# A change to a kernel

A Trainium2 kernel in raw Bass. Each change is traced through the code before it is run; then its result is given, and at the end why.

## The inputs

The reference program's inputs, by name, type and shape:

~~~text
x: float32 [8, 100, 256]
ctx_512: float32 [8, 361, 128]
L0_attn_Wk: float32 [256, 256]
L0_attn_bk: float32 [256]
L0_attn_Wv: float32 [256, 1024]
L0_attn_bv: float32 [1024]
L0_attn_Wf: float32 [1024, 256]
L0_attn_bf: float32 [256]
L0_xattn_Wq: float32 [256, 256]
L0_xattn_bq: float32 [256]
L0_xattn_Wk: float32 [128, 256]
L0_xattn_bk: float32 [256]
L0_xattn_Wv: float32 [128, 256]
L0_xattn_bv: float32 [256]
L0_ffn_W_shared: float32 [256, 256]
L0_ffn_b_shared: float32 [256]
L0_ffn_W_experts: float32 [8, 256, 256]
L0_ffn_b_experts: float32 [8, 256]
L0_ffn_W_router: float32 [8, 256]
L0_ffn_b_router: float32 [8]
L1_attn_w_qkv: float32 [768, 256]
L1_attn_w_proj: float32 [256, 256]
L1_attn_b_proj: float32 [256]
L1_xattn_Wq: float32 [256, 256]
L1_xattn_bq: float32 [256]
L1_xattn_Wk: float32 [128, 256]
L1_xattn_bk: float32 [256]
L1_xattn_Wv: float32 [128, 256]
L1_xattn_bv: float32 [256]
L1_xattn_Wo: float32 [256, 256]
L1_xattn_bo: float32 [256]
L1_ffn_centroids: float32 [8, 256]
L1_ffn_routing_bias: float32 [8]
L1_ffn_Wfc_r: float32 [8, 1024, 256]
L1_ffn_Wproj_r: float32 [8, 256, 1024]
L1_ffn_Wfc_sh: float32 [2, 1024, 256]
L1_ffn_Wproj_sh: float32 [2, 256, 1024]
L2_attn_w_qkv: float32 [256, 768]
L2_attn_b_qkv: float32 [768]
L2_attn_w_proj: float32 [256, 256]
L2_attn_b_proj: float32 [256]
L2_xattn_Wq: float32 [256, 1024]
L2_xattn_Wk: float32 [128, 1024]
L2_xattn_Wv: float32 [128, 1024]
L2_xattn_Wo: float32 [1024, 256]
L2_xattn_bo: float32 [256]
L2_ffn_w1_w: float32 [1024, 256]
L2_ffn_w1_s: float32 [1024]
L2_ffn_w2_w: float32 [1024, 256]
L2_ffn_w2_s: float32 [1024]
L2_ffn_h1_w: float32 [1024, 1024]
L2_ffn_h1_s: float32 [1024]
L2_ffn_h2_w: float32 [1024, 1024]
L2_ffn_h2_s: float32 [1024]
L2_ffn_w3_w: float32 [256, 1024]
L2_ffn_w3_s: float32 [256]
L3_attn_Wq: float32 [256, 256]
L3_attn_Wk: float32 [256, 64]
L3_attn_Wv: float32 [256, 64]
L3_attn_Wo: float32 [256, 256]
L3_xattn_Wq: float32 [256, 256]
L3_xattn_Wkv: float32 [512, 128]
L3_xattn_Wo: float32 [256, 256]
L3_ffn_gru_w_ih: float32 [3072, 256]
L3_ffn_gru_w_hh: float32 [3072, 1024]
L3_ffn_expr_w: float32 [1024, 256]
L3_ffn_ctx_w: float32 [1024, 256]
L3_ffn_ctx_b: float32 [1024]
L3_ffn_gate_w: float32 [8, 512, 256]
L3_ffn_up_w: float32 [8, 512, 256]
L3_ffn_down_w: float32 [8, 256, 512]
L3_ffn_shared_gate_w: float32 [512, 256]
L3_ffn_shared_up_w: float32 [512, 256]
L3_ffn_shared_down_w: float32 [256, 512]
~~~

## The kernel

This version passes the check below. Parts that the changes do not touch are left out, as marked.

~~~python
from contextlib import ExitStack, contextmanager
import numpy as np
import concourse.bass as bass
from concourse import mybir
F32 = mybir.dt.float32
I32 = mybir.dt.int32
ACT = mybir.ActivationFunctionType
ALU = mybir.AluOpType
AX = mybir.AxisListType.X
B, S, D, E = 8, 100, 256, 8
T = B * S
P = 128
C = D // P
NK, KR, KC = 361, 121, 3
# ... lines 15 to 22 left out
HALF = T // 2
LAP = 10
LAPS = S // LAP
ROWS = LAP * B
TILES = -(-T // P)
# ... lines 28 to 56 left out
AT_PAIRS = 15300
# ... lines 58 to 62 left out
AT_WIH = 37024
# ... lines 64 to 74 left out
PAIR_TILES = (T * 2 + E * (P - 1)) // P
TWO_HALVES = [(0, 0), (1, 0), (0, 1), (1, 1)] + [(f, half) for f in range(2, 8) for half in range(2)]
class Count:
    def __init__(self, eng, sems):
        self.eng, self.sems = eng, sems
        self.before, self.now = dict(d_evac=2, a_evac=2), {}
        self.lap, self.per, self.parity = None, {}, {"d": 0, "a": 0}
    def add(self, key, n=1):
        self.now[key] = self.now.get(key, 0) + n
        return self.now[key]
    def got(self, key):
        return self.now.get(key, 0)
    def value(self, key, n):
        value = self.before.get(key, 0) + n
        assert value > 0, (key, value)
        if self.lap is not None and self.per.get(key, 0):
            return self.lap * self.per[key] + value
        return value
    def wait(self, key, n):
        self.eng.wait_ge(self.sems[key], self.value(key, n))
    def next(self, key, n=1):
        self.wait(key, self.add(key, n))
    @contextmanager
    def laps(self, laps, per):
# ... lines 99 to 105 left out
        assert not wrong, (wrong, self.now)
        for key, n in per.items():
            self.before[key] = self.before.get(key, 0) + laps * n
        self.now, self.lap, self.per = {}, None, {}
def build(nc, dram, out):
    with ExitStack() as ctx:
        def sb(name, shape):
            return ctx.enter_context(nc.sbuf_tensor(name, shape, F32))
        def scratch(name, shape):
            return nc.dram_tensor(name, shape, F32, kind="Internal").ap()
        X = sb("X", [S, B * D])
        XN = sb("XN", [S, B * D])
        XNT = sb("XNT", [P, C, T])
        const = sb("const_sb", [P, CONST_N])
        arena = sb("arena", [P, ARENA])
        stats = sb("stats", [S, B, 8])
# ... lines 122 to 127 stand in the diff
        causalT = sb("causalT", [S, S])
        peak = sb("peak", [S, 8])
        peaks2 = sb("peaks2", [S, 3, 4, 2])
        rbias = sb("rbias", [S, E])
        banks = ctx.enter_context(nc.psum_tensor("banks", [P, 8, 512], F32))
# ... lines 133 to 139 left out
        pair_vals = scratch("pair_vals", (2 * T + 1, D))
        pair_rows = scratch("pair_rows", (PAIR_TILES * P, D))
        pair_outs = scratch("pair_outs", (PAIR_TILES * P, D))
# ... lines 143 to 164 left out
        def block_of(at_, *dims):
            n_ = int(np.prod(dims))
            names_ = "abc"[:len(dims)]
            a = arena[:, at_:at_ + n_]
# ... lines 169 to 178 stand in the diff
        pair_x = block_of(AT_PAIRS, 3, D)
        pair_xT = block_of(AT_PAIRS + 768, 2, C, P)
        pair_h = block_of(AT_PAIRS + 1280, 2, 8, P)
        pair_y = block_of(AT_PAIRS + 3328, 2, D)
# ... lines 183 to 192 left out
        rows_i = arena[0:S, at_sort + 444:at_sort + 460].bitcast(I32)
        tiles_c = arena[0:1, at_sort + 460:at_sort + 652].rearrange("p (t e) -> p t e", e=E)
        tiles_f = arena[0:1, at_sort + 652:at_sort + 676]
        tiles_i = arena[0:1, at_sort + 676:at_sort + 700].bitcast(I32)
        pair_back = arena[0:S, AT_W12:AT_W12 + 16 * D].rearrange("p (b k d) -> p b k d", b=B, k=2)
        assert at_sort + 772 <= AT_WORK
# ... lines 199 to 243 left out
        row_ids = row_src_flat.bitcast(I32).rearrange("p (k w) -> p k w", k=2)[:, :, D]
# ... lines 245 to 251 left out
        rows_il = lap_block(ROWS, 2).bitcast(I32)
        tops_l = lap_block(ROWS, 2 * LAPS).rearrange("p (c k) -> p c k", c=LAPS)
        r_inv = lap_block(ROWS, LAPS * E).rearrange("p (c e) -> p c e", c=LAPS)
# ... lines 255 to 261 left out
        tiles_pl = lap_block(1, 24 * E).rearrange("p (t e) -> p t e", e=E)
        tiles_fl = lap_block(1, 4 * 24).rearrange("p (k t) -> p k t", k=4)
# ... lines 264 to 272 stand in the diff
        def room(n, start=None):
            nonlocal at
# ... lines 275 to 334 left out
        assert at <= AT_WORK2, at
# ... lines 336 to 341 left out
        assert at <= ARENA, at
# ... lines 343 to 345 left out
        assert 7168 <= at - B * NKP and at <= AT_WC, at
        names = (
# ... lines 348 to 354 stand in the diff
            "l_zero", "l_sorted", "l_held", "l_up0", "l_up1", "l_up2", "l_down0", "l_down1", "l_down2", "l_shared",
            "l_px0", "l_px1", "l_px2", "l_py0", "l_py1", "l_back0", "l_back1", "l_back2", "l_back3",
            "l_const", "l_scales", "l_x", "l_xb", "l_wv", "l_wf", "l_wa", "l_wb", "l_wc", "l_rb", "l_w2", "l_s0", "l_s1",
            "l_s2", "l_s3", "l_w3", "l_gru", "l_cw", "l_h0", "l_h1", "l_gu", "l_dn", "l_ew", "l_seen", "l_expr", "l_pad",
            "o_turn", "l_out")
        sem = {name: ctx.enter_context(nc.semaphore(name)) for name in names}
        block = ctx.enter_context(nc.Block())
        RING = {"d": 4, "a": 6}
        MARK = {}
        UNIT = {}
        def load_of(stage, t):
            return 16 * (stage * sum(k % 3 == t % 3 for k in range(PAIR_TILES + 1)) + t // 3 + 1)
        def rows_of(stage, t, ring):
            return 16 * (stage * sum(k % ring == t % ring for k in range(PAIR_TILES)) + t // ring + 1)
        def kind_of(ph, i):
            return KINDS[ph][i // B] if 0 <= i < B * len(KINDS[ph]) else None
        def before(table, ph, i, own=0):
# ... lines 372 to 404 left out
        EXACT = ((0, 121), (121, 241), (241, 361))
# ... lines 406 to 416 left out
        def _(pe):
            n = Count(pe, sem)
            def open_unit(ring):
                n.wait(ring + "_evac", n.got(ring + "_evac") - 1)
# ... lines 421 to 423 left out
            def evacuated(ring, unit=None):
                n.wait(ring + "_evac", n.got(ring + "_evac") if unit is None else unit)
            def full(ring, last):
                last.then_inc(sem[ring + "_full"], 1)
# ... lines 428 to 443 left out
            def wait(name, value):
                if passed.get(name, 0) < value:
                    pe.wait_ge(sem[name], value)
                    passed[name] = value
            opened, ring, held = [0, 0], [1], []
# ... lines 449 to 457 left out
            def need(*key):
                _, _, evac, value = unit_of(key)
                wait(evac, value)
# ... lines 461 to 770 left out
            def wide_step(ph, i, r, e):
                p = 8 * (i - B) + 2 * r + e
                at_ = lambda p_: (B + p_ // 8, p_ % 8)
                if 0 <= p + 2 < 8 * B:
# ... lines 775 to 778 left out
                    for jj in range(2):
                        rows = slice(64 * jj, 64 * jj + 64)
# ... lines 781 to 911 left out
            def all_features(ring, parts, half):
                u, k = open_unit(ring)
                for i, (w, x) in enumerate(parts):
                    last = nc.tensor.matmul(u[:, 0:HALF], w, x[:, half * HALF:(half + 1) * HALF],
                                            start=i == 0, stop=i == len(parts) - 1)
                full(ring, last)
                return k
# ... lines 919 to 921 left out
            def router_rows(ring, batches):
                w = cent[:, :].rearrange("p (k e) -> p k e", k=C)
                u, _ = open_unit(ring)
                for n_, b in enumerate(batches):
                    for kk in range(C):
                        last = nc.tensor.matmul(u[0:S, n_ * E:(n_ + 1) * E], XNT[:, kk, columns_of(b)], w[:, kk, :],
                                                start=kk == 0, stop=kk == C - 1)
                full(ring, last)
            def features(w, units):
                for i in units:
                    k = all_features("a", [(w[:, kk, i // 2 * P:i // 2 * P + P], XNT[:, kk, :]) for kk in range(C)], i % 2)
# ... lines 933 to 942 left out
                full("d", last)
            def turn_pairs(stage, t):
# ... lines 945 to 960 stand in the diff
                    u, k = open_unit("a")
                    for q in range(4):
# ... lines 963 to 967 left out
                MARK["up0"].append(n.value("a_full", k))
                return k
            def pairs_down(t, k):
                evacuated("a", k)
                pe.wait_ge(sem["l_down%d" % (t % 3)], load_of(0, t))
# ... lines 973 to 976 left out
                MARK["down0"].append(n.value("d_full", k))
            for name in ("up0", "down0", "up1", "down1"):
                MARK[name] = []
# ... lines 980 to 1007 left out
            pe.wait_ge(sem["l_up%d" % shared_slot], load_of(0, PAIR_TILES))
            features(up_w[shared_slot], range(16))
            evacuated("a")
            pe.wait_ge(sem["l_down%d" % shared_slot], load_of(0, PAIR_TILES))
# ... lines 1012 to 1039 left out
            def token_products(i, w, units):
                rows = min(P, T - i * P)
                for q in range(units):
                    ring = "ad"[q % 2]
# ... lines 1044 to 1052 left out
            pe.wait_ge(sem["zeroed"], 1)
# ... lines 1054 to 1075 left out
            def rank_lap(lap, bank):
# ... lines 1077 to 1079 left out
                nc.tensor.matmul(banks[0:ROWS, bank, E:2 * E], ones[0:ROWS, 0:ROWS], chosen_l, start=True, stop=True, skip_group_check=True
                                 ).then_inc(sem["ranked"], 1)
# ... lines 1082 to 1100 left out
            def penalty_sum():
                pe.wait_ge(sem["pen_in"], 1)
                nc.tensor.matmul(banks[0:S, 3, 0:1], ones[0:ROWS, 0:S], pen[0:ROWS, 8:9], start=True, stop=True).then_inc(sem["pen_full"], 1)
            def gated_up(t):
                pairs_ready(1, t)
                for u_, ring in enumerate("ad"):
                    u, k = open_unit(ring)
                    for f in range(4):
                        for kk in range(C):
                            last = nc.tensor.matmul(u[:, f * P:f * P + P], gate_up_w[t % 3][:, u_, kk, f * P:f * P + P], pair_xT[:, t % 2, kk, :],
                                                    start=kk == 0, stop=kk == C - 1, skip_group_check=True)
                    full(ring, last)
                MARK["up1"].append(n.value("d_full", k))
                return k
            def gated_down(t, k):
                evacuated("d", k)
                pe.wait_ge(sem["l_down%d" % (t % 3)], load_of(1, t))
                u, k = open_unit("d")
                for f in range(4):
                    last = nc.tensor.matmul(u[:, 0:D], pair_h[:, t % 2, f, :], small_down_w[t % 3][:, f, :], start=f == 0, stop=f == 3)
# ... lines 1121 to 1142 stand in the diff
                if t + 1 < PAIR_TILES:
                    turn_pairs(1, t + 1)
                if t < PAIR_TILES:
                    ups.append(gated_up(t))
                if t == 11:
# ... lines 1148 to 1154 stand in the diff
            def take():
                n.next("a_full")
                bank = RING["a"] + n.parity["a"]
                n.parity["a"] ^= 1
                n.add("a_evac")
                return banks[:, bank, :]
            def evac(dst, rows, cols, func=ACT.Copy, scale=1.0):
                nc.scalar.activation(dst, like(dst, take()[0:rows, 0:cols]), func, scale=scale).then_inc(sem["a_evac"], 1)
# ... lines 1163 to 1166 left out
            def evacuate(dst, rows, cols, *key, func=ACT.Copy, bias=0.0, scale=1.0):
                u, evac_ = taken(*key)
                nc.scalar.activation(dst, u[0:rows, 0:cols], func, bias=bias, scale=scale).then_inc(sem[evac_], 1)
            def group_work(ph, i, r):
                qA = mem[ph].get("qA")
                for s, kind in enumerate(KINDS[ph]):
                    for g in range(2):
                        at_, four = i - group_slot(ph, s, g), columns_of(4 * g, 4)
                        soon = is_soon(ph, s)
                        if (at_, r) == (0, 1):
                            for kk in range(C):
                                evacuate(XNT[:, kk, four], P, 4 * S, ph, "xT", s, g, kk)
# ... lines 1179 to 1220 left out
                if (i, r) == next_at(ph):
                    for kk in range(C):
                        u, evac_ = taken(ph, "xT", len(KINDS[ph]), 0, kk)
                        nc.scalar.activation(XNT[:, kk, 0:4 * S], u[:, 0:4 * S], ACT.Copy).then_inc(sem[evac_], 1)
# ... lines 1225 to 1235 left out
            def values_of(ph, i, half):
                lo, hi, rows = ((0, 2, 120), (2, 3, KR))[half]
# ... lines 1238 to 1246 left out
            def exponentials(ph, i, t):
# ... lines 1248 to 1259 left out
                elif kind == "whole":
                    nc.scalar.activation(pT[0:121, 0:S], banks[0:121, 4, 0:S], ACT.Copy)
                    nc.scalar.activation(pT[0:120, S:KC * S], banks[0:120, 4, S:KC * S], ACT.Copy).then_inc(sem["t_free"], 1)
                else:
                    nc.scalar.activation(pT[0:S, 0:S], banks[0:S, 4, 0:S], ACT.Copy).then_inc(sem["t_free"], 1)
# ... lines 1265 to 1269 left out
            def wide_step(ph, i, r, e):
# ... lines 1271 to 1281 left out
                if 0 <= p < 8 * B:
# ... lines 1283 to 1285 left out
                    nc.scalar.activation(pTw[0:120, p % 2, 0, S:KC * S], banks[0:120, 4, S:KC * S], ACT.Copy).then_inc(sem["t_free"], 1)
# ... lines 1287 to 1377 left out
            gated = n.got("d_evac")
            for q, (f, half) in enumerate(TWO_HALVES):
                if q == 2:
                    turned_rest()
                if q >= 2:
                    n.wait("d_evac", gated + q - 1)
                u = take()
                nc.scalar.activation(silu2[:, q % 2, :], u[:, 0:HALF], ACT.Silu, scale=s2[:, 0, f:f + 1]
                                     ).then_inc(sem["a_evac"], 1)
            for i in range(16):
                dst = h1T if i < 8 else h0T
                for half in range(2):
                    u = take()
                    nc.scalar.activation(dst[:, i % 8, half * HALF:(half + 1) * HALF], u[:, 0:HALF], ACT.Gelu,
                                         scale=s2[:, 2 + i // 8, i % 8:i % 8 + 1]).then_inc(sem["a_evac"], 1)
            n.add("d_evac", 16 + 8)
            stream("C")
            for b in range(4, B):
                evac(XNT[:, :, columns_of(b)], P, 2 * S)
            for i in range(DRAINED, 2 * TILES):
                rows = min(P, T - i % TILES * P)
                act.wait_ge(sem["xw%d" % (i % 2)], stored(i - 2))
                for q in (0, 2, 4) if i < TILES else (0,):
                    evac(xw_out[0:rows, i % 2, 512 * q:512 * q + 512], rows, 512)
            n.add("d_evac", 1 + 4 * TILES - 3 * DRAINED)
            nc.scalar.preload_act_table(ACT.Sigmoid)
            with act.Fori(0, S // 2) as t:
                for i in range(2):
                    for c in range(2):
                        k = 2 * i + c + 1
                        us = slice(c * P, (c + 1) * P)
                        act.wait_ge(sem["pre"], 4 * t + k)
                        nc.scalar.activation(rz[:, c, :], pre[:, c, :], ACT.Sigmoid).then_inc(sem["rz_done"], 1)
# ... lines 1411 to 1422 stand in the diff
                evac(pair_h[:, t % 2, 4:8, :].rearrange("p f t -> p (f t)"), P, 512, ACT.Silu)
                if t == 7:
# ... lines 1425 to 1431 left out
        def _(dve):
# ... lines 1433 to 1453 left out
            def take():
                n.next("d_full")
                bank = RING["d"] + n.parity["d"]
                n.parity["d"] ^= 1
                n.add("d_evac")
                return banks[:, bank, :]
            def emptied(last):
                last.then_inc(sem["d_evac"], 1)
            def own():
                n.wait("d_evac", n.got("d_evac"))
            def kernel_rows(u, chunks, width=S):
                return u[:, 0:chunks * width].rearrange("p (k s) -> p k s", k=chunks)
            def evac(dst, rows, cols):
                emptied(nc.vector.tensor_copy(dst, like(dst, take()[0:rows, 0:cols])))
# ... lines 1468 to 1521 left out
            def statistics(b):
                step(nc.vector.bn_stats(stats[:, b, 0:6], X[:, b * D:(b + 1) * D]))
                step(nc.vector.bn_aggr(stats[:, b, 6:8], stats[:, b, 0:6]))
                if b % 4 >= 2:
                    some = slice(b - 2, b + 1) if b % 4 == 2 else slice(b, b + 1)
# ... lines 1527 to 1557 left out
            def tops_of(ph, i, c):
                kind, tops = kind_of(ph, i), mem[ph]["tops"]
                dve.wait_ge(sem["sc_full"], before(ROUNDS, ph, i, c + 1))
                if kind in ("first", "band", "causal"):
                    rows = banks[0:S, 0:4, 0:4 * S].rearrange("p j (c k) -> p j c k", c=4)
# ... lines 1563 to 1565 left out
                    nc.vector.tensor_reduce(dst, rows, AX, ALU.max, negate=True).then_inc(sem["sc_free"], 1)
# ... lines 1567 to 1582 left out
            def mask_rows(ph, i, t):
                dve.wait_ge(sem["t_full"], before(TILES_OF, ph, i, t + 1))
                rows = banks[0:S, 4:6, 0:4 * S].rearrange("p j (c q) -> p j c q", c=4)
                table = cst("window")[0:S, :] if kind_of(ph, i) == "band" else causalT[:, :]
                over = table.unsqueeze(1).unsqueeze(1).to_broadcast([S, 2, 4, S])
                nc.vector.tensor_tensor(rows, rows, over, ALU.add).then_inc(sem["t_masked"], 1)
# ... lines 1589 to 1624 left out
            def values_of(ph, i, half):
# ... lines 1626 to 1628 left out
                for m_, c in enumerate(((0, 1), (2,))[half]):
                    rows = (EXACT[c][1] - EXACT[c][0]) if whole else 120 if c < 2 else KR
# ... lines 1631 to 1659 left out
            def wide_step(ph, i, r, e):
# ... lines 1661 to 1681 left out
                if 0 <= p + 8 < 8 * B and v_ < 6:
                    c, half = v_ // 2, v_ % 2
                    u_, evac_ = taken(ph, "vW", j, v_)
                    rows = EXACT[c][1] - EXACT[c][0]
                    nc.vector.tensor_copy(vW[0:rows, j % 2, c, 512 * half:512 * half + 512], u_[0:rows, :]).then_inc(sem[evac_], 1)
            def stream(ph):
                for i in range(-3, items_of(ph) + 2):
# ... lines 1689 to 1694 left out
                    for r in range(4):
# ... lines 1696 to 1732 left out
                        for m in early_units(i, r) if ph == "A" and i < 40 else ():
                            u, evac_ = taken("A", "shared", m)
                            nc.vector.tensor_copy(early_h[:, m, :], u[:, 0:HALF]).then_inc(sem[evac_], 1)
# ... lines 1736 to 1750 left out
            nc.vector.memset(stats[:, :, :], 0.0).then_inc(sem["d_evac"], 2)
            nc.vector.memset(small[:, :, :, :], 0.0).then_inc(sem["a_evac"], 2)
# ... lines 1753 to 1821 left out
            def shared_rows(then=None, batches=range(B)):
                for b in batches:
                    xs = X[:, b * D:(b + 1) * D]
                    emptied(nc.vector.tensor_tensor(xs, xs, take()[0:S, 0:D], ALU.add))
                    if then is not None:
                        own()
                        then(b)
                own()
            def pair_tiles(stage, between=lambda t: None):
                def turned(t):
                    dve.wait_ge(sem["xt_full"], stage * PAIR_TILES + t + 1)
                    nc.vector.tensor_copy(pair_xT[:, t % 2].rearrange("p k t -> p (k t)"), banks[:, t % 2, 0:D]).then_inc(sem["xt_evac"], 1)
                turned(0)
                for t in range(PAIR_TILES + 1):
# ... lines 1836 to 1841 left out
                    if t >= 1:
                        k = t - 1
                        u = take()
                        if k >= 2:
                            dve.wait_ge(sem["l_p%s%d" % ("yv"[stage], k % 2)], rows_of(0, k - 2, 2))
# ... lines 1847 to 1868 left out
            n.wait("a_evac", n.got("a_evac"))
            step(nc.vector.tensor_tensor(small[:, 15], small[:, 14], rbias[:, :].unsqueeze(1).to_broadcast([S, B, E]), ALU.add))
            n.wait("d_evac", n.got("d_evac"))
# ... lines 1872 to 1908 left out
            n.wait("a_evac", n.got("a_evac"))
# ... lines 1910 to 1912 left out
            nc.vector.tensor_scalar(mean[:, :, :], mean[:, :, :], 1.0 / S, None, ALU.mult).then_inc(sem["zeroed"], 1)
            for i in range(DRAINED, 2 * TILES):
                rows = min(P, T - i % TILES * P)
# ... lines 1916 to 1956 left out
            def dots_of(k, chunk, at_):
                into = prod[:, at_, :]
                if k < 3:
                    x, y = ((expr, expr), (expr, seen), (seen, seen))[k]
                    last = nc.vector.tensor_tensor(into, x, y, ALU.mult)
                    if k == 1:
                        last.then_inc(sem["expr_used"], 1)
# ... lines 1964 to 2037 left out
            def lap_placed(lap, bank):
                dve.wait_ge(sem["ranked"], lap)
# ... lines 2040 to 2057 left out
            with dve.Fori(1, LAPS) as lap:
                chunk = bass.ds(lap - 1, 1)
                for k in range(LAP):
# ... lines 2061 to 2082 left out
                    if k == 7:
# ... lines 2084 to 2086 left out
                        nc.vector.memset(idle[:, 0:1], 0.0).then_inc(sem["seen_used"], 1)
# ... lines 2088 to 2090 left out
                    if k == 9:
                        dve.wait_ge(sem["l_expr"], 160 * lap + 160)
                        dots_of(0, bass.ds(lap, 1), 1)
                settled()
            last_lap = slice(LAPS - 1, LAPS)
# ... lines 2096 to 2116 stand in the diff
            step(nc.vector.tensor_tensor(square_l, count.unsqueeze(2).to_broadcast([1, E, E]), steps_l.unsqueeze(1).to_broadcast([1, E, E]), ALU.is_gt))
            step(nc.vector.tensor_reduce(tiles, square_l, AX, ALU.add))
# ... lines 2119 to 2127 left out
            step(nc.vector.scalar_tensor_tensor(region, expert, float(CAP // P), tile_no_l, ALU.mult, ALU.add))
            step(nc.vector.tensor_tensor(region, region, passed, ALU.subtract))
# ... lines 2130 to 2137 stand in the diff
            t7 = tabs.rearrange("p c e -> p (c e)")
            def penalty(t):
# ... lines 2140 to 2144 left out
                if t == 5:
# ... lines 2146 to 2151 left out
                    step(nc.vector.tensor_tensor(g4, g4, r_inv.unsqueeze(3).to_broadcast([ROWS, LAPS, E, E]), ALU.mult))
                if t == 6:
                    step(nc.vector.tensor_tensor(g4, g4, r_inv.unsqueeze(2).to_broadcast([ROWS, LAPS, E, E]), ALU.mult))
# ... lines 2155 to 2157 left out
                if t == 9:
# ... lines 2159 to 2161 left out
                    step(nc.vector.tensor_tensor(gr, gr, t7.unsqueeze(2).to_broadcast([ROWS, LAPS * E, E]), ALU.mult))
                if t == 10:
                    step(nc.vector.tensor_tensor(gsq, gram, gram, ALU.mult))
                    nc.vector.tensor_reduce(pen[0:ROWS, 8:9], gsq.rearrange("p c q -> p (c q)"), AX, ALU.add).then_inc(sem["pen_in"], 1)
                if t == 13:
                    dve.wait_ge(sem["pen_full"], 1)
                    dve.wait_ge(sem["l_tops"], 32)
# ... lines 2169 to 2172 left out
                if t == 17:
                    col = lambda i: small[:, i, :, 0:1]
                    n.next("gate_e")
# ... lines 2176 to 2184 stand in the diff
            steps = [0]
            def step(ins):
# ... lines 2187 to 2189 left out
            def norm_group(ph, s, g):
                for part, (lo, hi) in enumerate(((4 * g, 4 * g + 3), (4 * g + 3, 4 * g + 4))):
# ... lines 2192 to 2214 left out
            def gather(stage):
                for i in range(2):
                    pool.wait_ge(sem["l_py%d" % i], rows_of(stage, PAIR_TILES - 2 + i, 2))
# ... lines 2218 to 2269 left out
            nc.gpsimd.memset(idle_g[:, :], 0.0).then_inc(sem["set_done"], 1)
            for g in range(2):
# ... lines 2272 to 2288 stand in the diff
            def load(dst, name, s, n=16):
                sp.dma_start(dst, dram[name]).then_inc(sem[s], n)
# ... lines 2291 to 2325 left out
            for b in range(B):
                _, _, evac_, value = unit_of(("A", "pv", 3 * B + b))
                sp.wait_ge(sem[evac_], value)
                sp.dma_start(turned_rows[b], XNT[:, :, columns_of(b)]).then_inc(sem["o_turn"], 16)
# ... lines 2330 to 2336 left out
            words = lambda at_, n_: arena[:, at_:at_ + n_]
            sp.dma_start(words(up_at[0][1], 2048), fcs[E]).then_inc(sem["l_shared"], 16)
# ... lines 2339 to 2341 left out
            sp.dma_start(words(down_at[0][1], 2048), pjs[E]).then_inc(sem["l_shared"], 16)
            sp.wait_ge(sem["phase"], 1)
            sp.wait_ge(sem["zero_set"], 1)
            sp.dma_start(pair_rows.rearrange("(t p) d -> p t d", p=P), pair_y[:, 0].unsqueeze(1).to_broadcast([P, PAIR_TILES, D])
# ... lines 2346 to 2350 left out
            def expert_of(stage, t):
                return sp.value_load((tiles_i, expert_il)[stage][0:1, t:t + 1], min_val=0, max_val=E - 1)
# ... lines 2353 to 2360 stand in the diff
                sp.dma_start(words(up_at[stage][t % 3], 2048), experts[bass.ds(expert_of(stage, t), 1)].rearrange("o p n -> (o p) n")
                             if t < PAIR_TILES else experts[E + 1]).then_inc(sem["l_up%d" % (t % 3)], 16)
            def load_down(stage, t):
                if t == 1 and stage == 0:
                    sp.wait_ge(sem["d_full"], MARK["shared1_down"])
                if t >= 3:
                    sp.wait_ge(sem["d_full"], MARK["down%d" % stage][t - 3])
                experts, n_ = ((pjs, 2048), (dns, 1024))[stage]
                sp.dma_start(words(down_at[stage][t % 3], n_), experts[bass.ds(expert_of(stage, t), 1)].rearrange("o p n -> (o p) n")
                             if t < PAIR_TILES else experts[E + 1]).then_inc(sem["l_down%d" % (t % 3)], 16)
            def load_rows(stage, t):
                if t >= 3:
                    sp.wait_ge(sem["xt_full"], stage * PAIR_TILES + t - 2)
                sp.dma_start(pair_x[:, t % 3], pair_rows[t * P:t * P + P]).then_inc(sem["l_px%d" % (t % 3)], 16)
            def store_rows(stage, t):
                sp.wait_ge(sem["y_ready"], stage * PAIR_TILES + t + 1)
                sp.dma_start(pair_outs[t * P:t * P + P], pair_y[:, t % 2]).then_inc(sem["l_py%d" % (t % 2)], 16)
            def tile_transfers(stage, last):
# ... lines 2379 to 2387 left out
                for t in range(PAIR_TILES + 2):
                    if 3 <= t + 2 <= last:
                        load_up(stage, t + 2)
                    if t + 3 < PAIR_TILES:
                        load_rows(stage, t + 3)
                    if 3 <= t + 2 <= last:
                        load_down(stage, t + 2)
                    if t >= 2:
# ... lines 2396 to 2406 stand in the diff
                sp.wait_ge(sem["l_sorted"], 16 * 16 + 32 * LAPS)
                load_sorted(0)
                load_down(1, 0)
                load_sorted(1)
# ... lines 2411 to 2420 stand in the diff
                    if t == 5:
                        sp.wait_ge(sem["l_tops"], 16)
                        sp.dma_start(tops_back, top_rows.rearrange("(s b) k -> s b k", b=B)).then_inc(sem["l_tops"], 16)
                for i in range(2):
                    sp.wait_ge(sem["l_pv%d" % i], rows_of(0, PAIR_TILES - 2 + i, 2))
                for g in range(4):
                    for k in range(2):
                        rows = pair_vals[1 + k * T:1 + (k + 1) * T].rearrange("(s b) d -> s b d", b=B)
                        sp.dma_start(pair_back[:, 2 * g:2 * g + 2, k], rows[:, 2 * g:2 * g + 2]).then_inc(sem["l_fin%d" % g], 16)
            gus = dram["gu"].rearrange("(e p) n -> e p n", e=E3)
            dns = dram["dn"].rearrange("(e p) n -> e p n", e=E3)
            tile_transfers(0, PAIR_TILES)
# ... lines 2433 to 2435 left out
            sp.dma_start(mem["B"]["ctx"], ctx_rows).then_inc(sem["l_ctxs"], 16)
# ... lines 2437 to 2441 left out
            sp.dma_start(region_rows.rearrange("(e q r) w -> q e (r w)", q=112, r=8), blank.unsqueeze(1).to_broadcast([112, E, 8 * (D + 1)])
                         ).then_inc(sem["l_fill"], 16)
# ... lines 2444 to 2449 left out
                sp.dma_start(mem["C"]["ctx"], ctx_rows).then_inc(sem["l_ctxs"], 16)
# ... lines 2451 to 2462 left out
            for i in range(16):
                if i >= 4:
                    sp.wait_ge(sem["a_evac"], MARK["slots"][i - 4])
# ... lines 2466 to 2476 left out
            def store_tile(i):
                to, width = (xw, 3 * G) if i < TILES else (shown, G)
                at_ = i % TILES * P
                rows = min(P, T - at_)
                sp.dma_start(to[at_:at_ + rows, :], xw_out[0:rows, i % 2, 0:width]).then_inc(sem["xw%d" % (i % 2)], 16)
# ... lines 2482 to 2507 left out
            def load_expressions(lap, some):
                for t in some:
# ... lines 2510 to 2513 left out
            sp.dma_start(xn_rows.rearrange("(s b) d -> s (b d)", b=B), XN[:, :]).then_inc(sem["l_xnr"], 16)
            for i in range(DRAINED, 2 * TILES):
                units = 3 * min(i + 1, TILES) - 3 * DRAINED + max(i + 1 - TILES, 0)
                sp.wait_ge(sem["a_evac"], MARK["xw"]["a_evac"] + units)
                sp.wait_ge(sem["d_evac"], MARK["xw"]["d_evac"] + units + (i > DRAINED))
# ... lines 2519 to 2526 left out
            sp.dma_start(xw[T:T + 2 * B, :], xw_out[0:2 * B, 0, :]).then_inc(sem["l_pad"], 16)
            sp.wait_ge(sem["l_pad"], 16)
# ... lines 2529 to 2534 stand in the diff
                    load_x(row, i, 1)
# ... lines 2536 to 2538 left out
            def load_sources(chunk, lap):
                sp.wait_ge(sem["l_sorted"], 32 * lap + (16 * 16 - 32))
                for k in range(2):
                    sp.dma_start(row_src[:, k, 0:D], xn_chunks[chunk].rearrange("o p d -> (o p) d")).then_inc(sem["l_src"], 16)
            sp.wait_ge(sem["l_xnr"], 16)
# ... lines 2544 to 2546 left out
            def lap_transfers(lap, last):
                for i in range(2):
                    sp.wait_ge(sem["l_h%d" % i], 64 * LAP // 2 * lap + 64)
                sp.wait_ge(sem["seen_used"], lap)
                sp.dma_start(seen, seen_rows[bass.ds(lap - 1, 1)].rearrange("o p g -> (o p) g")).then_inc(sem["l_seen"], 16)
                for k in range(LAP - 1 if last else LAP):
                    transfers_of(LAP * lap + k, k % 2, lambda a, b_: (a * LAP // 2) * lap + (a * (k // 2) + b_), more=not last or k < LAP - 2)
                    if k == 2:
                        load_sources(bass.ds(lap - 1, 1), lap)
                    if k == 4:
                        sp.wait_ge(sem["expr_used"], lap)
                    if 4 <= k < 8:
                        load_expressions(bass.ds(lap, 1), ((0, 1, 2), (3, 4, 5), (6, 7), (8, 9))[k - 4])
            with sp.Fori(1, LAPS - 1) as lap:
                lap_transfers(lap, False)
            lap_transfers(LAPS - 1, True)
            sp.wait_ge(sem["seen_used"], LAPS)
# ... lines 2564 to 2566 left out
            sp.dma_start(seen[0:early], seen_rows[LAPS - 1][0:early]).then_inc(sem["l_seen"], 16)
            for i in range(2):
                sp.wait_ge(sem["l_x%d" % i], 64 * (S // 2))
            sp.wait_ge(sem["h_new"], 2 * S + 2)
# ... lines 2571 to 2578 stand in the diff
                sp.wait_ge(sem["phase"], 5 + g)
                sp.dma_start(out[4 * g:4 * g + 4].rearrange("b s d -> s b d"), X[:, 4 * g * D:4 * g * D + 4 * D].rearrange("s (b d) -> s b d", b=4)
# ... lines 2581 to 2592 left out
def pack(where, total, parts):
    out = np.zeros((P, total), np.float32)
    for name, (at, m) in where.items():
        a = parts[name]
        a = a.reshape(1, -1) if a.ndim == 1 else a
        assert a.shape[1] == m, (name, a.shape, m)
# ... lines 2599 to 2673 left out
def kernel(**inputs):
# ... lines 2675 to 2678 left out
    dram = {name: nc.dram_tensor(name, m.shape, F32, kind="ExternalInput").ap() for name, m in arrays.items()}
# ... lines 2680 to 2682 left out
~~~

## The check

Each version is built for the chip and then run in the instruction-level simulator with its race detector on. The run must end, and the outputs must be finite and agree with the reference within bounds. A version can fail by a data race, a semaphore race, a deadlock, NaN or inf, wrong values, a read of memory that it has not written, or a refusal by the build. The simulator fills memory that was never written with NaN and refuses most reads of bytes that still belong to an earlier tile.

## Change 1, to the kernel above

~~~diff
--- before.py
+++ after.py
@@ -122,6 +122,7 @@
         rstd = sb("rstd", [S, 2 * B])
         idle = sb("idle", [S, 96])
         idle_g = sb("idle_g", [S, 1])
+        idle_a = sb("idle_a", [S, 1])
         small = sb("small", [S, 16, B, E])
         cent = sb("cent", [P, C * E])
         kone = sb("kone", [P, 1])
@@ -169,10 +170,12 @@
             return a if len(dims) == 1 else a.rearrange("p (%s) -> p %s" % (" ".join(names_), " ".join(names_)), **dict(zip(names_[:-1], dims)))
         up_at = ((AT_FW, AT_W12, AT_FW2), (0, 3072, 6144))
         down_at = ((AT_FW + 2048, AT_W12 + 2048, AT_PJ3), (2048, 5120, 8192))
-        held_at = 9216
+        held_at = AT_WIH - 1024
         up_w = [block_of(a_, 2, 1024) for a_ in up_at[0]]
         gate_up_w = [block_of(a_, 2, 2, 512) for a_ in up_at[1]]
         held_down = block_of(held_at, 4, D)
+        shared_gu = block_of(AT_WIH - 3072, 2, 2, 512)
+        up3 = arena[:, 14400:15200].rearrange("p (r t) -> p r t", r=2)
         shared_slot = PAIR_TILES % 3
         down_w = [block_of(a_, 8, D) for a_ in down_at[0]]
         small_down_w = [block_of(a_, 4, D) for a_ in down_at[1]]
@@ -264,9 +267,11 @@
         expert_il = lap_block(1, 24).bitcast(I32)
         region_il = lap_block(1, 24).bitcast(I32)
         assert lap_at <= xw_out_at + 3072
-        sorted_flat = arena[:, 20000:20000 + 5 * (D + 1)]
-        sorted_x = sorted_flat.rearrange("p (i w) -> p i w", i=5)
-        sorted_ids = sorted_flat.bitcast(I32).rearrange("p (i w) -> p i w", i=5)[:, :, D:D + 1]
+        ROW_RING = 7
+        sorted_flat = arena[:, 19200:19200 + ROW_RING * (D + 1)]
+        sorted_x = sorted_flat.rearrange("p (i w) -> p i w", i=ROW_RING)
+        sorted_ids = sorted_flat.bitcast(I32).rearrange("p (i w) -> p i w", i=ROW_RING)[:, :, D:D + 1]
+        assert 19200 + ROW_RING * (D + 1) <= 21400
         h3 = arena[:, 10240:13440].rearrange("p (f t) -> p f t", f=4)
         silu3 = arena[:, 13440:14240].rearrange("p (r t) -> p r t", r=2)
         at = 0
@@ -348,7 +353,7 @@
             "d_full", "d_evac", "a_full", "a_evac",
             "xn", "root_in", "root_out", "gate_d", "gate_e", "turn0", "turn1", "v_step", "a_step", "silu", "phase", "raw",
             "gates0", "gates1", "pre", "rz_done", "n_in", "n_done", "h_new", "h_turned", "xw0", "xw1", "l_x0", "l_x1", "l_whh",
-            "pen_in", "pen_full", "ranked", "seen_used", "expr_used", "scored", "zeroed", "l_xnr", "l_src", "l_fill", "l_tops", "l_pv0", "l_pv1", "l_fin0", "l_fin1", "l_fin2", "l_fin3", "l_pz0", "l_pz1", "l_pz2", "l_pz3", "l_pz4",
+            "pen_in", "pen_full", "ranked", "seen_used", "expr_used", "scored", "zeroed", "l_xnr", "l_src", "l_fill", "l_tops", "l_pv0", "l_pv1", "l_fin0", "l_fin1", "l_fin2", "l_fin3", "l_pz0", "l_pz1", "l_pz2", "l_pz3", "l_pz4", "l_pz5", "l_pz6", "prod_in", "prod_done",
             "m_full0", "m_full1", "m_evac0", "m_evac1", "sc_full", "sc_free", "t_full", "t_masked", "t_free", "t_free_d", "ln", "known", "rotated", "set_open", "set_done", "y_set", "psum_set", "g_step", "peaks", "scaled", "divided", "gelu", "gates_ready", "doubled",
             "l_ctxs", "l_wo", "l_wa0", "l_small",
             "picked", "placed", "tiles_known", "zero_set", "xt_full", "xt_evac", "y_ready",
@@ -945,16 +950,16 @@
                 if stage == 0:
                     pe.wait_ge(sem["l_px%d" % (t % 3)], rows_of(0, t, 3))
                 else:
-                    pe.wait_ge(sem["l_pz%d" % (t % 5)], 16 * (t // 5 + 1))
+                    pe.wait_ge(sem["l_pz%d" % (t % ROW_RING)], 16 * (t // ROW_RING + 1))
                 if t >= 2:
                     pe.wait_ge(sem["xt_evac"], stage * PAIR_TILES + t - 1)
                 for kk in range(C):
-                    rows = pair_x[:, t % 3, kk * P:kk * P + P] if stage == 0 else sorted_x[:, t % 5, kk * P:kk * P + P]
+                    rows = pair_x[:, t % 3, kk * P:kk * P + P] if stage == 0 else sorted_x[:, t % ROW_RING, kk * P:kk * P + P]
                     last = nc.tensor.transpose(banks[:, t % 2, kk * P:kk * P + P], rows, ident)
                 last.then_inc(sem["xt_full"], 1)
             def pairs_ready(stage, t):
                 pe.wait_ge(sem["xt_evac"], stage * PAIR_TILES + t + 1)
-                pe.wait_ge(sem["l_up%d" % (t % 3)], load_of(stage, t) + (16 if stage and t % 3 == shared_slot else 0))
+                pe.wait_ge(sem["l_up%d" % (t % 3)], load_of(stage, t))
             def pairs_up(t):
                 pairs_ready(0, t)
                 for half in range(2):
@@ -1121,22 +1126,23 @@
                 full("d", last)
                 MARK["down1"].append(n.value("d_full", k))
             def gated_features(i):
-                for u_, ring in enumerate("ad"):
+                for u_ in range(2):
                     f = i // 2
-                    all_features(ring, [(gate_up_w[shared_slot][:, u_, kk, f * P:(f + 1) * P], XNT[:, kk, :]) for kk in range(C)], i % 2)
-            pe.wait_ge(sem["l_up%d" % shared_slot], load_of(1, shared_slot))
-            for i in range(5):
+                    all_features("a", [(shared_gu[:, u_, kk, f * P:(f + 1) * P], XNT[:, kk, :]) for kk in range(C)], i % 2)
+            pe.wait_ge(sem["l_gu"], 16)
+            for i in range(7):
                 gated_features(i)
             rank_lap(LAPS, 2)
-            for i in range(5, 8):
-                gated_features(i)
-            MARK["shared3_up"] = n.value("d_full", n.got("d_full"))
+            gated_features(7)
             def held_rows(batches):
                 for b in batches:
                     tokens("d", [(h3[:, f, columns_of(b)], held_down[:, f, :]) for f in range(4)], D)
-            evacuated("d")
             pe.wait_ge(sem["l_held"], 16)
+            pe.wait_ge(sem["prod_done"], 7)
             held_rows(range(4))
+            pe.wait_ge(sem["prod_done"], 8)
+            held_rows(range(4, 5))
+            evacuated("a")
             turn_pairs(1, 0)
             ups = []
             for t in range(PAIR_TILES + 1):
@@ -1148,7 +1154,7 @@
                     penalty_sum()
                 if t >= 1:
                     gated_down(t - 1, ups[t - 1])
-            held_rows(range(4, B))
+            held_rows(range(5, B))
         @block.scalar
         def _(act):
             n = Count(act, sem)
@@ -1411,12 +1417,13 @@
                         nc.scalar.activation(omz[:, us], pre[:, c, P:2 * P], ACT.Sigmoid, scale=-1.0)
                         act.wait_ge(sem["n_in"], 4 * t + k)
                         nc.scalar.activation(cand[:, us], t1[:, us], ACT.Tanh).then_inc(sem["n_done"], 1)
-            gated = n.got("d_evac")
             def gated_features(i):
-                u = take()
                 if i >= 2:
-                    n.wait("d_evac", gated + i - 1)
-                nc.scalar.activation(silu3[:, i % 2, :], u[:, 0:HALF], ACT.Silu).then_inc(sem["a_evac"], 1)
+                    act.wait_ge(sem["prod_done"], i - 1)
+                evac(silu3[:, i % 2, :], P, HALF, ACT.Silu)
+                nc.scalar.activation(up3[:, i % 2, :], take()[:, 0:HALF], ACT.Copy).then_inc(sem["a_evac"], 1)
+                n.wait("a_evac", n.got("a_evac"))
+                nc.scalar.activation(idle_a[:, :], idle_a[:, :], ACT.Copy).then_inc(sem["prod_in"], 1)
             for i in range(8):
                 gated_features(i)
             for t in range(PAIR_TILES):
@@ -2096,21 +2103,13 @@
             dve.wait_ge(sem["l_seen"], 16 * (LAPS - 1 + 5))
             dots_of(1, last_lap, 0)
             dots_of(2, last_lap, 1)
-            def gated_features(i):
-                n.next("a_evac")
-                emptied(nc.vector.tensor_tensor(h3[:, i // 2, i % 2 * HALF:i % 2 * HALF + HALF], take()[:, 0:HALF], silu3[:, i % 2, :], ALU.mult))
-            gated_features(0)
             settle()
             norms_of(last_lap)
-            gated_features(1)
             scores_of(last_lap)
-            gated_features(2)
             top_of(last_lap, 0)
-            gated_features(3)
             top_of(last_lap, 1)
             lap_chosen()
             signal("scored")
-            gated_features(4)
             lap_placed(LAPS, 2)
             count, tiles, first, end = (count_l[:, k] for k in range(4))
             step(nc.vector.tensor_tensor(count, base_l[0:1], count_l[:, 4], ALU.subtract))
@@ -2130,8 +2129,7 @@
             step(nc.vector.tensor_scalar(region, region, float(E * CAP // P - 1), None, ALU.min))
             step(nc.vector.tensor_copy(expert_il, expert))
             nc.vector.tensor_copy(region_il, region).then_inc(sem["tiles_known"], 1)
-            for i in range(5, 8):
-                gated_features(i)
+            n.add("a_evac", 16)
             g4 = gram.rearrange("p c (e f) -> p c e f", e=E)
             gr = gram.rearrange("p c (e f) -> p (c e) f", e=E)
             sums_of = lambda a: a.rearrange("p c (e f) -> p (c e) f", e=E)
@@ -2176,9 +2174,9 @@
                     step(nc.vector.tensor_scalar(col(2), col(12), 1.0, None, ALU.add))
                     step(nc.vector.reciprocal(col(5), col(2)))
                     step(nc.vector.tensor_tensor(col(7), col(12), col(5), ALU.mult))
-            shared_rows(batches=range(4))
+            shared_rows(batches=range(5))
             pair_tiles(1, penalty)
-            shared_rows(batches=range(4, B))
+            shared_rows(batches=range(5, B))
             pairs_back(1, lambda g: phase_over() if g % 2 else None)
         @block.gpsimd
         def _(pool):
@@ -2272,17 +2270,25 @@
                 norm_group("C", 1, g)
             norm_group("C", 2, 0)
             pool.wait_ge(sem["l_fill"], 16)
+            def products(some):
+                for i in some:
+                    pool.wait_ge(sem["prod_in"], i + 1)
+                    nc.gpsimd.tensor_tensor(h3[:, i // 2, i % 2 * HALF:i % 2 * HALF + HALF], up3[:, i % 2, :], silu3[:, i % 2, :], ALU.mult
+                                            ).then_inc(sem["prod_done"], 1)
             for lap in range(1, LAPS + 1):
+                if lap == LAPS:
+                    products(range(7))
                 pool.wait_ge(sem["placed"], lap + 1)
                 pool.wait_ge(sem["l_src"], 32 * lap)
                 for k in range(2):
                     nc.gpsimd.indirect_dma_start(region_rows[:, :], bass.IndirectOffsetOnAxis(ap=rows_il[:, k:k + 1], axis=0),
                                                  row_src[:, k, :], None).then_inc(sem["l_sorted"], 16)
+            products(range(7, 8))
             for t in range(PAIR_TILES):
                 pool.wait_ge(sem["y_ready"], PAIR_TILES + t + 1)
                 if t >= 1:
                     pool.wait_ge(sem["l_pv%d" % ((t - 1) % 2)], rows_of(0, t - 1, 2))
-                nc.gpsimd.indirect_dma_start(pair_vals[:, :], bass.IndirectOffsetOnAxis(ap=sorted_ids[:, t % 5], axis=0),
+                nc.gpsimd.indirect_dma_start(pair_vals[:, :], bass.IndirectOffsetOnAxis(ap=sorted_ids[:, t % ROW_RING], axis=0),
                                              pair_y[:, t % 2], None).then_inc(sem["l_pv%d" % (t % 2)], 16)
         @block.sync
         def _(sp):
@@ -2353,8 +2359,6 @@
             def load_up(stage, t):
                 if t == 1 and stage == 0:
                     sp.wait_ge(sem["a_full"], MARK["shared1_up"])
-                if t == shared_slot and stage == 1:
-                    sp.wait_ge(sem["d_full"], MARK["shared3_up"])
                 if t >= 3:
                     sp.wait_ge(sem["da"[stage == 0] + "_full"], MARK["up%d" % stage][t - 3])
                 experts = (fcs, gus)[stage]
@@ -2396,11 +2400,12 @@
                         store_rows(stage, t - 2)
             region_tiles = region_rows.rearrange("(t p) w -> t p w", p=P)
             def load_sorted(t):
-                if t >= 5:
-                    sp.wait_ge(sem["xt_full"], PAIR_TILES + t - 4)
-                    sp.wait_ge(sem["l_pv%d" % ((t - 5) % 2)], rows_of(0, t - 5, 2))
+                if t >= ROW_RING:
+                    sp.wait_ge(sem["xt_full"], PAIR_TILES + t - ROW_RING + 1)
+                    sp.wait_ge(sem["l_pv%d" % ((t - ROW_RING) % 2)], rows_of(0, t - ROW_RING, 2))
                 at_ = sp.value_load(region_il[0:1, t:t + 1], min_val=0, max_val=E * CAP // P - 1)
-                sp.dma_start(sorted_x[:, t % 5], region_tiles[bass.ds(at_, 1)].rearrange("o p w -> (o p) w")).then_inc(sem["l_pz%d" % (t % 5)], 16)
+                sp.dma_start(sorted_x[:, t % ROW_RING], region_tiles[bass.ds(at_, 1)].rearrange("o p w -> (o p) w")
+                             ).then_inc(sem["l_pz%d" % (t % ROW_RING)], 16)
             def region_transfers():
                 sp.wait_ge(sem["tiles_known"], 2)
                 load_up(1, 0)
@@ -2411,10 +2416,11 @@
                 load_up(1, 1)
                 load_sorted(2)
                 load_down(1, 1)
+                load_sorted(3)
                 for t in range(PAIR_TILES - 2):
+                    if t + 4 < PAIR_TILES:
+                        load_sorted(t + 4)
                     load_up(1, t + 2)
-                    if t + 3 < PAIR_TILES:
-                        load_sorted(t + 3)
                     load_down(1, t + 2)
                     if t == 3:
                         sp.dma_start(top_rows.rearrange("(c p) k -> p c k", p=ROWS), tops_l).then_inc(sem["l_tops"], 16)
@@ -2529,6 +2535,8 @@
             for i in range(2):
                 sp.wait_ge(sem["xw%d" % i], stored(2 * TILES - 2 + i))
             load_expressions(slice(0, 1), range(LAP))
+            sp.dma_start(words(AT_WIH - 3072, 2048), gus[E]).then_inc(sem["l_gu"], 16)
+            sp.dma_start(words(held_at, 1024), dns[E]).then_inc(sem["l_held"], 16)
             def transfers_of(row, i, at_, more=True):
                 sp.wait_ge(sem["n_in"], at_(4, 2 * i + 2))
                 if more:
@@ -2571,8 +2579,6 @@
             for j in range(4):
                 sp.dma_start(seen[early:ROWS, 256 * j:256 * j + 256], h[32 * j:32 * j + B, 1, :]).then_inc(sem["l_seen"], 16)
             sp.wait_ge(sem["h_turned"], 2 * S + 2)
-            sp.dma_start(words(up_at[1][shared_slot], 2048), gus[E]).then_inc(sem["l_up%d" % shared_slot], 16)
-            sp.dma_start(words(held_at, 1024), dns[E]).then_inc(sem["l_held"], 16)
             load_sources(slice(LAPS - 1, LAPS), LAPS)
             region_transfers()
             for g in range(2):
~~~

### Trace

1. The diff, in order:
   - Adds tensor `idle_a` [S,1].
   - Moves `held_at` to `AT_WIH - 1024` and adds `shared_gu` at `AT_WIH - 3072` and `up3` at 14400:15200.
   - Grows the sorted ring from 5 to 7 slots at 19200.
   - Adds semaphores `l_pz5`, `l_pz6`, `prod_in` and `prod_done`.
   - PE: `turn_pairs` uses the new ring, `pairs_ready` loses its extra 16, the shared features all use ring "a" with `shared_gu` and `l_gu`, and `held_rows` splits 4, 1, 3 behind `prod_done`.
   - ACT: `gated_features` evacuates both units to `silu3` and `up3`, then bumps `prod_in` through `idle_a`.
   - DVE: loses the eight products, adds 16 to its `a_evac` count, and `shared_rows` splits 5 and 3.
   - Pool: `products` writes `h3`, and its scatter indexes the new ring.
   - SP: the `shared3_up` wait goes, `load_sorted` runs further ahead, and the `gus[E]` and `dns[E]` loads move before the recurrence.

2. Space inside the arena. `AT_WIH` is 37024, so `shared_gu` covers 33952..36000 and `held_down` 36000..37024, adjacent and disjoint. `h3` is 10240..13440, `silu3` 13440..14240, `up3` 14400..15200, and `pair_x` starts at 15300. `pair_y` starts at 15300+3328=18628 and ends at 19140, below 19200. The ring is 7·257=1799 words, ending at 20999, under the 21400 assert. The earlier occupants of 33952..37024, 14400..15200 and 19200..20000 are in lines left out, so nothing is concluded about them.

3. Do the weight counts agree? `PAIR_TILES` is (1600+1016)//128 = 20, so `shared_slot` is 2. Indices 2, 5, ..., 20 give seven stage-0 loads of `l_up2`, a value of 112. `load_of(1, 2)` is 16·(7+0+1)=128. The former shared load on that semaphore is removed, and so is the `+ (16 if ...)`. The first stage-1 load of slot 2 brings exactly 128, and tile 5 brings 144, so the counts agree. The removed `shared3_up` wait guarded a read of `gate_up_w[shared_slot]` by the shared features. They now read `shared_gu`, so that reader is gone.

4. `l_gu` stands in the unchanged part of `names`, and the printed passing code shows no use of it. Whether an omitted line increments it cannot be seen. On the printed lines the only increment is the new DMA's 16, which meets `pe.wait_ge(sem["l_gu"], 16)`. `l_held` likewise moves with its only printed load.

5. Slot reuse on ACT, Pool and PE. Unit 0: `evac(silu3[:, 0])`, the Copy into `up3[:, 0]`, a wait on ACT's own `a_evac`, then the idle activation raises `prod_in` to 1. Pool waits 1, multiplies, and raises `prod_done` to 1. Unit 2 reuses slot 0 behind `act.wait_ge(sem["prod_done"], 1)`. Unit 4 waits 3. Unit 7 waits 6, which is product 5, the last user of slot 1. Both slot buffers are ordered. Pool's operands are all SBUF, which matters because the Trainium skill's PSUM page states that GpSimd cannot touch PSUM; the copy into `up3` serves that.

6. Could the last lap deadlock? PE runs features 0..6, then `rank_lap(LAPS, 2)`, then feature 7. Pool runs products 0..6 before waiting for `placed` of the last lap. Those products need only ACT's units 0..6, which need only PE's first seven features and Pool's earlier products. DVE's last lap no longer waits for gated units. Pool's product 7 follows the scatters, whose `placed` signal comes from DVE after PE's ranking. No cycle forms. `held_rows(range(4))` reads half 0 of each `h3` feature, written by the even units 0, 2, 4 and 6; `prod_done` 7 covers them. Batch 4 belongs to the other half and waits for 8.

7. The evacuation counts. ACT takes two "a" units for each of 8 features, 16 increments, matching DVE's `n.add("a_evac", 16)`. The "a" parity changes by an even number on both sides. The "d" ring loses eight units on PE together with eight `take()` calls on DVE, also even. ACT's old `gated = n.got("d_evac")` is used only by the removed wait. DVE takes five held units, then stage-1 pairs, then three, as PE issues them.

8. The sorted ring. Tiles 0..3 load before the loop, and iteration t loads t+4. Tile 7 at t=3 waits `xt_full` 20+7-7+1=21, tile 0 turned, and `l_pv0` at 16, tile 0 scattered. The weights of tile 0 are already loaded, and `load_up(1, 4)` was issued at t=2. Tile 19 at t=15 waits 33 and the scatter of tile 12, whose weights are long since loaded. Each slot's `l_pz` gains one 16 per use, matching `16 * (t // ROW_RING + 1)`. No stall and no missed reader is found.

9. The helper in step 5 has an input of its own: `nc.scalar.activation(idle_a[:, :], idle_a[:, :], ACT.Copy)`. Who writes `idle_a` before i=0? The tensor is created by this diff, so every reference to it stands in the diff. There are two: the `sb("idle_a", [S, 1])` declaration and this activation. The printed `memset(idle_g[:, :], 0.0)` fills a different tensor, and `memset(idle[:, 0:1], 0.0)` another. Allocation writes nothing.

10. Could the function skip the read? The ScalarE page of the Trainium skill gives ACTIVATE as `func(scale * in + bias)`, so Copy consumes its input stream. The destination is also `idle_a`, but the first instruction reads before it writes. The 100 partitions hold the simulator's NaN fill at i=0. This tensor is never used by the real dataflow, so the final outputs need not become NaN. The check nevertheless lists reading unwritten memory as a failure in itself. The waits on `a_evac` do not initialise this input.

11. Weighing. The ring, product handshake, counts and lap ordering close on the printed lines. Overlap with omitted buffers and any omitted use of `l_gu` remain possible but unshown. The read of `idle_a` by ACT's first gated feature is certain on every schedule, and no line in the diff supplies its bytes. The forecast is a stop at that unwritten read; the neighbouring possibility is that the same event is reported as NaN on the way.

Verdict before the run: it reads memory that it has not written, or goes out of bounds (chance of passing: 12 in 100).

### Result

The version read memory that it had not written, or went out of bounds.

~~~text
RuntimeError: Attempt to read data for sbuf tensor idle_a (id: 15) accessed memory that's uninitialized
~~~

## Trying a fix

Steps 9 and 10 already found it: the message's `idle_a` (id 15) is the helper Copy's input, unwritten at i=0. An initialised input is needed; `up3`, already awaited through `a_evac`, supplies one without another engine's memset. A `prod_in` wait orders the repeated `idle_a` writes.

~~~diff
--- before.py
+++ after.py
@@ -1424,5 +1424,7 @@
                 nc.scalar.activation(up3[:, i % 2, :], take()[:, 0:HALF], ACT.Copy).then_inc(sem["a_evac"], 1)
                 n.wait("a_evac", n.got("a_evac"))
-                nc.scalar.activation(idle_a[:, :], idle_a[:, :], ACT.Copy).then_inc(sem["prod_in"], 1)
+                if i >= 1:
+                    act.wait_ge(sem["prod_in"], i)
+                nc.scalar.activation(idle_a[:, :], up3[0:S, i % 2, 0:1], ACT.Copy).then_inc(sem["prod_in"], 1)
             for i in range(8):
                 gated_features(i)
~~~

`up3[0:S, i % 2, 0:1]` is written and its evacuation awaited before the Copy, so the read is initialised. The slot's next write waits for Pool's product, which itself waits for this Copy's `prod_in`. The added wait counts only earlier ACT increments and cannot block on Pool. No space is added. The remaining risk is a second fault, hidden so far: arena overlap with left-out buffers or an unseen count around the relocated weights. Chance of passing: 73 in 100.

The patched version passed the check.

The pass confirms that `idle_a` as an input was the fault and shows no second one in the simulator; the patched version was not run on a chip. The new input is real written data, so the patch cures the fault and keeps the whole change. Whether the `prod_in` wait is needed no run tested alone. A memset of `idle_a`, ordered before ACT's first feature, would also supply the bytes.

## Why change 1 failed

The rule, from the check, is that every byte such a Copy reads must have been written, even if its value is never used. Before the change no helper existed: DVE's `gated_features` ran `n.next("a_evac")` on the evacuation itself and then multiplied.

On a chip (not run) only the checker's objection applies. The Trainium skill's ScalarE page gives ACTIVATE as `func(scale * in + bias)`, so the instruction would copy leftover values into a tensor nothing else reads in the diff, and its increment would still follow the wait on `a_evac`. Arithmetic on leftover bits reaches no output.

The trace in hindsight. Step 9 decided it, and step 10 rightly kept the outputs apart from the failed read.

The ring end 20999, the `l_up2` values 112 and 128, and the `load_sorted` waits 21 and 33 all hold. Steps 2 and 4 left the earlier occupants of the moved buffers and any unseen use of `l_gu` open. The failing run stopped too early to settle them; the patched version keeps those buffers and that semaphore, and passes the simulator.

To carry over. When an instruction is added, even one that only carries a semaphore increment, check that every byte it reads has been written, and that the write is ordered before the first such read. Also check whether the real producer's own completion count could be waited on instead.
